# Chunked tanh recurrence feeding a top-two mixture-of-experts layer

A Trainium2 kernel in Tile, and a series of changes to it. Each change is traced through the code, then its result is given.

The scan loop `for s in range(S0, 64)` advances the recurrence on TensorE, VectorE and ScalarE, and a table of fractional steps (`at`, `run`) weaves routing work between its matmuls. Routing handles 16 tiles of 128 tokens in four groups: logits, the two best experts, slot positions summed in `pos_ps`, and a token table summed in `inv_ps`, while `rows_out` stores each group's rows to `rows_d`. The expert loop then walks `steps`, eight per unit: `front` forms the gate and up products, `gate` applies Silu and splits the result, and `back` multiplies by the down weights and scatter-adds into `out`. Weights arrive through three `raw` slots, are split into high and low parts piece by piece (by `first_weights` for the first expert, under `split_at` for the later ones), and live in two slots per tag of `wpool`. The framework derives the waits from the order in which the code names reads and writes, and flags checked at the end select fallbacks for overflowing experts or chunk starts that did not converge.

## The inputs

The reference program's inputs, by name, type and shape:

~~~text
x: float32 [2, 1024, 256]
cond_1024: float32 [2, 256]
L0_cond_Wx: float32 [256, 256]
L0_cond_Wh: float32 [256, 256]
L0_cond_b: float32 [256]
L0_ffn_gate_w: float32 [8, 256]
L0_ffn_wg: float32 [8, 1024, 256]
L0_ffn_wu: float32 [8, 1024, 256]
L0_ffn_wd: float32 [8, 256, 1024]
~~~

## The kernel

This version passes the check below. Parts that the changes do not touch are left out, as marked.

~~~python
from contextlib import ExitStack
import concourse.bass as bass
import concourse.tile as tile
from concourse import mybir
from concourse.bass import ds
from concourse._compat import with_exitstack
F32 = mybir.dt.float32
F32R = mybir.dt.float32r
F16 = mybir.dt.float16
I32 = mybir.dt.int32
U32 = mybir.dt.uint32
AF = mybir.ActivationFunctionType
ALU = mybir.AluOpType
AX = mybir.AxisListType
PSUM = bass.MemoryType.PSUM
DRAM = bass.MemoryType.DRAM
P = 128
D = 256
NT = 2048
L = 16
R = 16
E = 8
FF = 1024
NIC = FF // P
SPE = NT // P
MT = 4
CAPS = (640, 608, 544, 480, 480, 480)
FIRST = 2
TAIL = 2
ROW = D + E
S0 = 8
S16 = 28
GRP = 4
NA = 8
ET = 2
TOL = 2.0**-18
# ... lines 37 to 39 left out
    def __init__(self, tc, engine):
        self.tc, self.engine = tc, engine
    def __getattr__(self, name):
        f = getattr(self.engine, name)
        return lambda *a, **k: self.tc.keep_in_program_order(f(*a, **k))
@with_exitstack
def rnn_moe(ctx, tc, xT, xrows, h0T, Wx, Wh, b, gw, W, out):
# ... lines 47 to 49 left out
    cst = ctx.enter_context(tc.tile_pool(name="cst", bufs=1))
    dram = ctx.enter_context(tc.tile_pool(name="dram", bufs=1, space=DRAM))
    ov = ctx.enter_context(tc.tile_pool(name="ov", bufs=1))
    wctx = ctx.enter_context(ExitStack())
    rows_d = dram.tile([NT, ROW], F32, name="rows_d")
    ig = cst.tile([P, 2, P + E], F32, name="ig")
    ident = cst.tile([P, P], F32, name="ident")
    iota_i = cst.tile([P, P], I32, name="iota_i")
    iota_f = cst.tile([P, P], F32, name="iota_f")
    part_i = cst.tile([P, R], I32, name="part_i")
    tokp1 = cst.tile([P, R], F32, name="tokp1")
    tok16 = cst.tile([P, R, 2], F16, name="tok16")
    iota16 = cst.tile([P, P], F16, name="iota16")
    trash = cst.tile([P, E * SPE // MT, MT], F32, name="trash").rearrange("p a b -> p (a b)")
    trash_i = cst.tile([P, E * SPE // MT, MT], I32, name="trash_i")
    upper = cst.tile([P, P], F16, name="upper")
    ones16 = cst.tile([P, P], F16, name="ones16")
    base = cst.tile([P, E], F16, name="base")
    keyc = cst.tile([P, E], F32, name="keyc")
    most = cst.tile([P, E, SPE], F32, name="most")
# ... lines 70 to 90 left out
    def thresholds():
        pool.tensor_scalar(most, iota_f[:, 0:SPE].unsqueeze(1).to_broadcast([P, E, SPE]), float(P), None, ALU.mult)
        caps = CAPS + (MT * P,) * FIRST
        for cap in dict.fromkeys(caps):
            k, n, full = caps.index(cap), caps.count(cap), cap // P
            pool.memset(most[:, k : k + n, 0:full], 2.0**20)
            if cap % P:
                pool.memset(most[:, k : k + n, full : full + 1], float(cap))
    pl = Pools()
    def open_pools(c):
        pl.wpool = c.enter_context(tc.tile_pool(name="wpool", bufs=2))
        pl.rawp = c.enter_context(tc.tile_pool(name="rawp", bufs=3))
        pl.hidp = c.enter_context(tc.tile_pool(name="hidp", bufs=4))
        pl.gp = c.enter_context(tc.tile_pool(name="gp", bufs=13))
        pl.pgu = c.enter_context(tc.tile_pool(name="pgu", bufs=4, space=PSUM))
        pl.ptp = c.enter_context(tc.tile_pool(name="ptp", bufs=2, space=PSUM))
        pl.py = c.enter_context(tc.tile_pool(name="py", bufs=1, space=PSUM))
    def open_late_pools(c):
        pl.yp = c.enter_context(tc.tile_pool(name="yp", bufs=4))
        pl.exp_ = c.enter_context(tc.tile_pool(name="extra", bufs=2))
    open_pools(wctx)
    rt = wctx.enter_context(tc.tile_pool(name="rt", bufs=2))
    def pgu_tile():
        return pl.pgu.tile([P, 512], F32, name="pgu_t", tag="pgu")
    def ptr_tile():
        return pl.ptp.tile([P, 512], F32, name="ptr", tag="ptr")
    def y_tile(i):
        return pl.py.tile([P, 512], F32, name=f"yb{i}")
    def raw_tile():
        return pl.rawp.tile([P, 2048], F32, name="raw", tag="raw")
    def split_tiles():
        t = {}
        for nm in ("gu_g", "gu_u"):
            t[nm] = [pl.wpool.tile([P, 2, FF], F32R, name=f"{nm}{i}", tag=f"{nm}{i}") for i in range(2)]
        t["d"] = [pl.wpool.tile([P, NIC, D], F32R, name=f"wd{i}", tag=f"wd{i}") for i in range(2)]
        return t
    def flat(t):
        return t.rearrange("p a c -> p (a c)")
    NAMES = ("gu_g", "gu_u", "d")
    def split_piece(t, raws, n):
        c, o = n // 2, n % 2 * 1024
        hi, lo = (flat(v)[:, o : o + 1024] for v in t[NAMES[c]])
        raw = raws[c][:, o : o + 1024]
        act.copy(hi, raw)
        return lambda: vec.tensor_tensor(lo, raw, hi.bitcast(F32), ALU.subtract)
    inv = cst.tile([P, P], F32, name="inv")
    gidx = cst.tile([P, P], I32, name="gidx")
    sidx = cst.tile([P, P], I32, name="sidx")
    flags = cst.tile([P, 3], F32, name="flags")
    flags_i = cst.tile([P, 3], I32, name="flags_i")
    inv_e = cst.tile([P, ET], F32, name="inv_e")
    def gather_index(gi, v):
        vec.tensor_scalar(gi, v, -1.0, 0.0, ALU.add, ALU.max)
    def scatter_index(si, v, e_):
        vec.scalar_tensor_tensor(e_, v, 0.0, trash[:, 0 : v.shape[1]], ALU.is_equal, ALU.mult)
        vec.scalar_tensor_tensor(si, v, -1.0, e_, ALU.add, ALU.add)
# ... lines 147 to 151 left out
    pl.xp = wctx.enter_context(tc.tile_pool(name="xp", bufs=2))
    def token_parts(pool, n):
        return [pool.tile([P, 2, n * P], F32R, name=f"{nm}{n}") for nm in ("xhi", "xlo")]
    def transpose_tokens(x, tiles, which, ks, pt=None):
        n = len(ks) * len(which) * P
        pt = ptr_tile()[:, 0:n] if pt is None else pt[:, 0:n]
        pt = pt.rearrange("p (k i c) -> p k i c", k=len(ks), i=len(which))
        for m, k in enumerate(ks):
            for j, i in enumerate(which):
                pe(nc.tensor.transpose(pt[:, m, j, :], tiles[i][:, k * (P + E) : k * (P + E) + P], ident))
        c = slice(which[0] * P, (which[-1] + 1) * P)
        kk = slice(ks[0], ks[-1] + 1)
        pf = pt.rearrange("p k i c -> p k (i c)")
        hi, lo = (t[:, kk, c] for t in x)
        act.copy(hi, pf)
        vec.tensor_tensor(lo, pf, hi.bitcast(F32), ALU.subtract)
    c1 = wctx.enter_context(ExitStack())
    rp = c1.enter_context(tc.tile_pool(name="rp", bufs=1))
    hp = c1.enter_context(tc.tile_pool(name="hp", bufs=3))
    rows2 = ov.tile([P, GRP * ROW], F32, name="rows2")
    wx = rp.tile([P, 2, D], F32, name="wx")
    wh = rp.tile([P, 2, D], F32, name="wh")
    bs = rp.tile([P, 2], F32, name="bs")
    h0 = rp.tile([P, 2, 2], F32, name="h0")
    zl = cst.tile([P, P], F32, name="zl")
    warm = rt.tile([P, 1], F32, name="warm")
    vec.memset(zl, 0.0)
    def load_x(eng, a, c):
        for k in range(2):
            eng.dma_start(xs[k][:, a:c], xT[k * P : (k + 1) * P, a:c])
    nc.sync.dma_start(wx, Wx.rearrange("(k p) h -> p k h", p=P))
    load_x(act, 1024, 1280)
    nc.sync.dma_start(bs, b.rearrange("(j p) -> p j", p=P))
    act.activation(warm, zl[:, 0:1], AF.Tanh)
    for c in range(4):
        constants(c)
    load_x(nc.sync, 1280, 1536)
    nc.sync.dma_start(h0, h0T.rearrange("(k p) b -> p k b", p=P))
    nc.sync.dma_start(wh, Wh.rearrange("(k p) h -> p k h", p=P))
    for a, c in ((1536, 2048), (0, 512), (512, 1024)):
        load_x(nc.sync, a, c)
    gwv = gw.rearrange("(k p) e -> p k e", p=P)
    nc.sync.dma_start(ig[:, 0, P : P + E], gwv[:, 0, :])
    nc.sync.dma_start(ig[:, 1, 0:E], gwv[:, 1, :])
    def start_output():
        nc.sync.dma_start(out[0:NT, :], xrows)
        nc.sync.dma_start(out[NT : NT + MT * P, :], xrows[0 : MT * P, :])
    wh16 = rp.tile([P, 2, D], F16, name="wh16")
    wxs = [rp.tile([P, 2, D], F32R, name=f"wx{i}") for i in range(2)]
# ... lines 201 to 204 left out
    xw = [
        pl.hidp.tile([P, 512], F32R, name=nm, tag=nm).bitcast(F32).rearrange("p (j i t) -> p j i t", j=2, i=2)
# ... lines 207 to 212 left out
    def fl(t):
        return t.rearrange("p b q -> p (b q)")
    def bq(t):
        return t.rearrange("p (b q) -> p b q", b=2)
# ... lines 217 to 221 left out
    def x_first(i):
        r = S0 + i
        pt = ptr_tile()[:, 0 : 2 * P].rearrange("p (j t) -> p j t", j=2)
        for j in range(2):
            for k in range(2):
                pe(nc.tensor.matmul(pt[:, j, :], lhsT=wx[:, k, j * P : (j + 1) * P], rhs=xs[k][:, r * P : (r + 1) * P], start=(k == 0), stop=(k == 1)))
        vec.tensor_tensor(xw[r // 2][:, :, i, :], pt, bs.unsqueeze(2).to_broadcast([P, 2, P]), ALU.add)
    def x_split(n, k, eng, low=pool):
        m = order[n]
        hi, lo = (t[:, k, :] for t in xparts[n % 2])
        x = xs[k][:, m * 2 * P : (m + 1) * 2 * P]
        (act.copy if eng is act else eng.tensor_copy)(hi, x)
        low.tensor_tensor(lo, x, hi.bitcast(F32), ALU.subtract)
    def x_product(n, j):
        m = order[n]
        pt = ptr_tile()[:, 0 : 2 * P]
        ops = [(wxs[a][:, k, j * P : (j + 1) * P], xparts[n % 2][c][:, k, :]) for k in range(2) for a, c in ((0, 0), (1, 0), (0, 1))]
        for i, (l, r) in enumerate(ops):
            pe(nc.tensor.matmul(pt, lhsT=l, rhs=r, start=(i == 0), stop=(i == len(ops) - 1)))
        return pt
    def x_store(n, j, pt):
        vec.tensor_scalar(xw[order[n]][:, j].rearrange("p i t -> p (i t)"), pt, bs[:, j : j + 1], None, ALU.add)
    def seed(s, fresh=None):
        sh = 3 - s // L
        r = s % L
        for j in range(2):
            to = bq(acc[s % 2][j])[:, :, sh:64]
            if j == 1 and fresh is not None:
                vec.tensor_scalar(to, bq(fresh[:, r % 2 * P : (r % 2 + 1) * P])[:, :, 0 : 64 - sh], bs[:, j : j + 1], None, ALU.add)
            else:
                copy = act.copy if j == 1 and s >= 50 else vec.tensor_copy
                copy(to, bq(xw[r // 2][:, j, r % 2, :])[:, :, 0 : 64 - sh])
    early_tiles, late_tiles = [], []
    NO = len(CAPS)
    NS = -(-max(CAPS) // P)
    valid = ov.tile([P, E, SPE], F32, name="valid")
    key = ov.tile([P, E], F32, name="key")
    cnt = ov.tile([P, E], F32, name="cnt")
    ohk = ov.tile([P, E, E], F32, name="ohk")
    place = ov.tile([P, E, E], F32, name="place")
    rk = ov.tile([P, E], F32, name="rk")
    eid = ov.tile([P, E], F32, name="eid")
    eid_i = ov.tile([P, E], I32, name="eid_i")
    slot5 = ov.tile([P, NO, NS, E], F32, name="slot5")
    slots = ov.tile([P, NO * NS], F32, name="slots")
    gi5 = ov.tile([P, NO * NS], I32, name="gi5")
    si5 = ov.tile([P, NO * NS], I32, name="si5")
    gap = ov.tile([P, 1], F32, name="gap")
    eq = ov.tile([P, NO * NS], F32, name="eq")
    sel = ov.tile([P, R, E], F16, name="sel")
    hot_space = spare[1].bitcast(F16)
    groups = []
    for g in range(R // GRP):
        o = (g % 2) * 4 * GRP * P
        gr = {"r0": g * GRP, "n": GRP}
        space = rows2 if g == 2 else xs[g % 3 % 2][:, 0 : GRP * ROW]
        gr["rows"] = space.rearrange("p (i c) -> p i c", c=ROW)
        gr["am"], gr["bv"] = (hot_space[:, o + c * 2 * GRP * P : o + (c + 1) * 2 * GRP * P].rearrange("p (i m) -> p i m", m=P) for c in range(2))
        groups.append(gr)
    def route_tile(gr, r):
        i = r - gr["r0"]
        if i == 0:
            gr["mx"] = rt.tile([P, gr["n"], 8], F32, name="mx")
            gr["mi"] = rt.tile([P, gr["n"], 8], U32, name="mi")
        pt = ptr_tile()[:, 0:ROW]
        for k in range(2):
            pe(nc.tensor.matmul(pt[:, k * P : (k + 1) * P + E], lhsT=hall[k][:, r, :], rhs=ig[:, k, :], start=(k == 0), stop=(k == 1), skip_group_check=True))
        act.copy(gr["rows"][:, i, :], pt)
    def route_max(gr, r):
        i = r - gr["r0"]
        lg = gr["rows"][:, i, P : P + E]
        vec.max(gr["mx"][:, i, :], lg)
        vec.max_index(gr["mi"][:, i, :], gr["mx"][:, i, :], lg)
    def route_choice(gr):
        n = gr["n"]
        gr["oh"] = oh = rt.tile([P, n, 2, E], F32, name="oh")
        vec.tensor_tensor(
            oh,
            iota_f[:, 0:E].unsqueeze(1).unsqueeze(1).to_broadcast([P, n, 2, E]),
            gr["mi"][:, :, 0:2].unsqueeze(3).to_broadcast([P, n, 2, E]),
            ALU.is_equal,
        )
        vec.tensor_tensor(sel[:, gr["r0"] : gr["r0"] + n, :], oh[:, :, 0, :], oh[:, :, 1, :], ALU.add)
        gr["dl"] = dl = rt.tile([P, n], F32, name="dl")
        vec.tensor_tensor(dl, gr["mx"][:, :, 1], gr["mx"][:, :, 0], ALU.subtract)
    def rows_out(gr, cs):
        a, b = gr["r0"] * P, (gr["r0"] + gr["n"]) * P
        for o, e in cs:
            nc.sync.dma_start(rows_d[a:b, o:e].rearrange("(i p) c -> p i c", p=P), gr["rows"][:, :, o:e])
    def route_exp(gr):
        gr["ex"] = rt.tile([P, gr["n"]], F32, name="ex")
        act.activation(gr["ex"], gr["dl"], AF.Exp)
    def route_position(gr):
        n, r0 = gr["n"], gr["r0"]
        w = n + 1
        ops = [(ones16, base.unsqueeze(1).to_broadcast([P, w, E]), pos_ps), (upper, sel[:, r0 : r0 + n, :], pos_ps[:, 0:n, :])]
        for r in range(r0 + n):
            m = max(0, r - r0 + 1)
            ops.append((ones16, sel[:, r : r + 1, :].to_broadcast([P, w - m, E]), pos_ps[:, m:w, :]))
        for m, (l, x, o) in enumerate(ops):
            pe(nc.tensor.matmul(
                o.rearrange("p i e -> p (i e)"), lhsT=l, rhs=x,
                start=(m == 0), stop=(m == len(ops) - 1), skip_group_check=True))
    def route_code(gr):
        n = gr["n"]
        rows = route_rows(gr)
        tmp = rt.tile([P, n, 2, E], F32, name="tmp")
        next(rows)
        vec.tensor_tensor(tmp, gr["oh"], pos_ps[:, 0:n, :].unsqueeze(2).to_broadcast([P, n, 2, E]), ALU.mult)
        code = rt.tile([P, n, 2], F32, name="code")
        next(rows)
        vec.tensor_reduce(code, tmp, AX.X, ALU.add)
        next(rows, None)
        big = 1.5 * 2.0**23 * P
        vv = rt.tile([P, n, 2], F32, name="vv")
        vec.tensor_scalar(vv, code, 0.5 - P / 2, big, ALU.add, ALU.add)
        gr["v"] = v = rt.tile([P, 2 * n, 2], F16, name="v")
        twice = lambda t: t.rearrange("p i c -> p (i c)").unsqueeze(2).to_broadcast([P, 2 * n, 2])
        vec.tensor_scalar(v, twice(vv), -big, 1.0 / P, ALU.add, ALU.mult)
        gr["m"] = m = rt.tile([P, 2 * n, 2], F16, name="m")
        vec.scalar_tensor_tensor(m, v, -float(P), twice(code), ALU.mult, ALU.add)
    def early_gap():
        vec.tensor_scalar(gap, pos_ps[:, GRP, 0:1], -1.0 / P, float(ET), ALU.mult, ALU.add)
        vec.tensor_scalar(base[:, 0:1], gap, 0.0, None, ALU.max)
    def route_onehot(gr, part):
# ... lines 347 to 357 left out
    def route_slots(gr, i):
        for c in range(2):
            first = gr["r0"] + i == 0 and c == 0
            last = gr["r0"] + i == R - 1 and c == 1
            pe(nc.tensor.matmul(inv_ps, lhsT=gr["am"][:, 2 * i + c, :], rhs=gr["bv"][:, 2 * i + c, :], start=first, stop=last, skip_group_check=True))
    def route_rows(gr):
        n, ex = gr["n"], gr["ex"]
        sm = rt.tile([P, n], F32, name="sm")
        vec.tensor_scalar(sm, ex, 1.0, None, ALU.add)
        yield
        pr = rt.tile([P, n, 2], F32, name="pr")
        vec.reciprocal(pr[:, :, 0], sm)
        yield
        vec.tensor_tensor(pr[:, :, 1], ex, pr[:, :, 0], ALU.mult)
        ohp = rt.tile([P, n, 2, E], F32, name="ohp")
        pool.tensor_tensor(ohp, gr["oh"], pr.unsqueeze(3).to_broadcast([P, n, 2, E]), ALU.mult)
        pool.tensor_tensor(gr["rows"][:, :, P : P + E], ohp[:, :, 0, :], ohp[:, :, 1, :], ALU.add)
    def gather(idx, rows=rows_d):
        xg = pl.gp.tile([P, ROW], F32, name="xg")
        nc.gpsimd.indirect_dma_start(
            out=xg, out_offset=None, in_=rows[:, :],
            in_offset=bass.IndirectOffsetOnAxis(ap=idx, axis=0),
        )
        return xg
    def scatter(idx, y):
        return nc.gpsimd.indirect_dma_start(
            out=out[:, :], out_offset=bass.IndirectOffsetOnAxis(ap=idx, axis=0),
            in_=y, in_offset=None, compute_op=ALU.add,
        )
    def early_slots():
        gather_index(gidx[:, 0:ET], inv_ps[:, 0:ET])
        vec.tensor_copy(inv_e, inv_ps[:, 0:ET])
        eq_e = rt.tile([P, ET], F32, name="eq_e")
        scatter_index(sidx[:, 0:ET], inv_e, eq_e)
        early_tiles.extend(gather(gidx[:, i : i + 1], rows_d[0 : NA * P, :]) for i in range(ET))
    x4 = token_parts(pl.xp, MT)
    def early_turn():
        transpose_tokens(x4, early_tiles, range(ET), [0, 1], pgu_tile())
    def all_slots():
        n = SPE * (FIRST - 1) + MT
        gather_index(gidx[:, ET:n], inv_ps[:, ET:n])
        vec.tensor_copy(inv, inv_ps)
        late_tiles.extend(gather(gidx[:, i : i + 1]) for i in range(ET, MT))
        vec.scalar_tensor_tensor(key, pos_ps[:, GRP, :], 8.0, keyc, ALU.mult, ALU.subtract)
        vec.scalar_tensor_tensor(cnt, iota_f[:, 0:E], -float(P * SPE), pos_ps[:, GRP, :], ALU.mult, ALU.add)
        scatter_index(sidx[:, ET:n], inv[:, ET:n], eq[:, 0 : n - ET])
    def expert_order():
        row = lambda t: t.unsqueeze(1).to_broadcast([P, E, E])
        col = lambda t: t.unsqueeze(2).to_broadcast([P, E, E])
        vec.tensor_tensor(place, row(key), col(key), ALU.is_gt)
        vec.tensor_reduce(rk, place, AX.X, ALU.add)
        vec.tensor_tensor(ohk, row(rk), col(iota_f[:, 0:E]), ALU.is_equal)
        yield
        vec.tensor_tensor(place, ohk, row(iota_f[:, 0:E]), ALU.mult)
        vec.tensor_reduce(eid, place, AX.X, ALU.add)
        vec.tensor_copy(eid_i, eid)
        yield
        vec.tensor_tensor(place, ohk, row(cnt), ALU.mult)
        vec.tensor_reduce(cnt, place, AX.X, ALU.add)
        vec.tensor_tensor(valid, cnt.unsqueeze(2).to_broadcast([P, E, SPE]), most, ALU.is_gt)
        yield
        sh = [P, NO, NS, E]
        of = inv.rearrange("p (e j) -> p j e", e=E)[:, 0:NS, :]
        vec.tensor_tensor(slot5, of.unsqueeze(1).to_broadcast(sh), ohk[:, 0:NO, :].unsqueeze(2).to_broadcast(sh), ALU.mult)
        vec.tensor_reduce(slots.rearrange("p (k j) -> p k j", k=NO), slot5, AX.X, ALU.add)
        yield
        sv = slots.rearrange("p (k j) -> p k j", k=NO)
        vec.scalar_tensor_tensor(sv, valid[:, 0:NO, 0:NS], 0.0, sv, ALU.is_equal, ALU.mult)
        gather_index(gi5, slots)
        scatter_index(si5, slots, eq)
        yield
        vec.tensor_reduce(flags[:, 1:2], valid, AX.XY, ALU.add)
    first_raws = [{}, {}]
    def first_load(e, c):
        first_raws[e][c] = raw_tile()
        nc.sync.dma_start(first_raws[e][c], W[e][:, c * 2048 : (c + 1) * 2048])
    def first_weights(c, o):
        hi, lo = (flat(v) for v in w_first[NAMES[c]])
        raw = first_raws[0][c]
        cc = slice(o, o + 512)
        if c == 0:
            pool.tensor_copy(hi[:, cc], raw[:, cc])
        else:
            act.copy(hi[:, cc], raw[:, cc])
        (pool if c == 0 else vec).tensor_tensor(lo[:, cc], raw[:, cc], hi[:, cc].bitcast(F32), ALU.subtract)
    df = ov.tile([P, 2, 2, 63], F32, name="df")
    def chunk_starts():
        for k in range(2):
            vec.tensor_tensor(df[:, k], inj[47][0][:, k, :, 1:64], bq(hall[k][:, L - 1, :])[:, :, 0:63], ALU.subtract)
    todo = {}
    def at(step, f, *args):
        todo.setdefault(step, []).append(lambda: f(*args))
    def run(step):
        for t in sorted(t for t in todo if t <= step):
            for f in todo.pop(t):
                f()
    for c in range(3):
        at(16 + c, first_load, 0, c)
        at(36 + 4 * c, first_load, 1, c)
        for o in range(4):
            at((22, 29, 37)[c] + 2 * o, first_weights, c, 512 * o)
    at(28, start_output)
    at(40, thresholds)
    maxima = {r: r + 49.5 for r in range(R)}
    maxima.update({9: 59.5, 10: 60.6, 11: 61, 12: 62.2, 13: 62.3, 14: 64.05, 15: 64.06})
    for g, gr in enumerate(groups):
        for r in range(gr["r0"], gr["r0"] + gr["n"]):
            at(r + 49, route_tile, gr, r)
            at(maxima[r], route_max, gr, r)
    def group(g, choice, exp, position, code, hot, slots):
        gr = groups[g]
        at(choice, route_choice, gr)
        at(exp, route_exp, gr)
        at(choice + 0.1, rows_out, gr, ((0, P), (P + E, ROW)))
        at(position, route_position, gr)
        at(code, route_code, gr)
        at(code, rows_out, gr, ((P, P + E),))
        for part, t in enumerate(hot):
            at(t, route_onehot, gr, part)
        for i in range(gr["n"]):
            at(slots, route_slots, gr, i)
    group(0, 52.5, 52.6, 53.5, 53.5, (54, 54, 55), 56.5)
    group(1, 56.5, 56.6, 57.5, 57.5, (58, 58, 58), 59.9)
    at(58.1, early_gap)
    at(60, early_slots)
    group(2, 61, 61.1, 62, 62, (62.4, 64.1, 64.1), 65.12)
    at(63.5, early_turn)
    group(3, 64.07, 64.08, 65.1, 65.13, (65.2, 65.3, 66.3), 67.65)
    at(64.09, act.activation, warm, zl[:, 0:1], AF.Silu)
    at(67.65, all_slots)
    at(68.6, chunk_starts)
    inj = {}
    for s, q in ((15, 2), (31, 1), (47, 0)):
        t = (rp if q else ov).tile([P, 2, 2, 64], F16 if s + 1 < S16 else F32, name=f"inj{s}")
        inj[s] = (t, q)
        if q:
            nc.gpsimd.memset(t[:, :, :, 0:q], 0.0)
        for k in range(2):
            nc.gpsimd.tensor_copy(t[:, k, :, q], h0[:, k, :])
    vec.tensor_copy(flat(wxs[0]), flat(wx))
    vec.tensor_tensor(flat(wxs[1]), flat(wx), flat(wxs[0]).bitcast(F32), ALU.subtract)
# ... lines 499 to 506 left out
    for s in range(S0, 64):
        if s > S0:
            blocks = [(0, 0), (1, 0), (0, 1), (1, 1)] if s % 2 == 0 else [(0, 0), (0, 1), (1, 0), (1, 1)]
            w = wh16 if s < S16 else wh
            for i, (j, k) in enumerate(blocks):
                if i == 2:
                    run(s - 0.5)
# ... lines 514 to 532 left out
        else:
            half = s + 1 < S16
            t = hp.tile([P, 2, 2, 64], F16 if half else F32, name="h16" if half else "h32")
# ... lines 536 to 543 left out
        if s + 2 < 64:
            seed(s + 2, late and late[2])
        if late:
            x_store(*late)
# ... lines 548 to 555 left out
    okm = ov.tile([P, 1], F32, name="okm")
    okh = ov.tile([P, 1], F16, name="okh")
    def starts_flag(ps):
        pe(nc.tensor.matmul(ps, lhsT=ones16, rhs=okh, start=True, stop=True))
        vec.tensor_scalar(flags[:, 0:1], ps, P - 0.5, None, ALU.is_lt)
        vec.tensor_tensor(flags[:, 2:3], flags[:, 0:1], flags[:, 1:2], ALU.add)
        vec.tensor_copy(flags_i, flags)
    def starts_check():
        vec.tensor_tensor(df, df, df, ALU.mult)
        vec.tensor_scalar(df, df, TOL * TOL, None, ALU.is_le)
        vec.tensor_reduce(okm, df, AX.XYZ, ALU.min)
        vec.tensor_copy(okh, okm)
    def loop_tile(pool, rank, kth):
        hit = pool.tile([P, E, SPE], F32, name="hit")
        ht = pool.tile([P, SPE], F32, name="ht")
        hk = pool.tile([P, E], F32, name="hk")
        he = pool.tile([P, E, E], F32, name="he")
        oh = pool.tile([P, E], F32, name="ooh")
        oe = pool.tile([P, 1], F32, name="oe")
        oe_i = pool.tile([P, 1], I32, name="oe_i")
        oinv = pool.tile([P, 1], F32, name="oinv")
        oeq = pool.tile([P, 1], F32, name="oeq")
        gi = pool.tile([P, 1], I32, name="ogidx")
        si = pool.tile([P, 1], I32, name="osidx")
# ... lines 580 to 593 left out
    with ExitStack() as c2:
        open_late_pools(c2)
        def products(lhs_rhs, pt=None):
            if pt is None:
                pt = pgu_tile()
            for i, j in ((0, 0), (1, 0), (0, 1)):
                for n, (a, b) in enumerate(lhs_rhs):
                    pe(nc.tensor.matmul(
                        pt, lhsT=a[i], rhs=b[j],
                        start=(i + j + n == 0), stop=(j == 1 and n == len(lhs_rhs) - 1), skip_group_check=True))
            return pt
        def gated(pg, pu, between=lambda: None):
            g = pl.hidp.tile([P, 512], F32, name="g", bufs=2)[:, 0 : pg.shape[1]]
            act.activation(g, pg, AF.Silu)
            vec.tensor_tensor(g, g, pu, ALU.mult)
            between()
            return g
        def halves(src, space=None):
            n = src.shape[1]
            if space is None:
                hh = pl.hidp.tile([P, 512], F32R, name="hh")
                hl = pl.hidp.tile([P, 512], F32R, name="hl")[:, 0:n] if 2 * n > 512 else hh[:, n : 2 * n]
            else:
                hh, hl = space[:, 0:512], space[:, 512 : 512 + n]
            hh = hh[:, 0:n]
            act.copy(hh, src)
            vec.tensor_tensor(hl, src, hh.bitcast(F32), ALU.subtract)
            return hh, hl
        def pick(ts, k, c):
            return [t[:, k, c] for t in ts]
        class Job:
            def __init__(j, e=None, k=None, ids=None):
                j.e, j.k, j.ids = e, k, ids
                j.w, j.raws = None, {}
            def load(j, c):
                if c == 0:
                    if j.e is not None:
                        j.src = W[j.e]
                    else:
                        e = nc.values_load(j.ids, engines=[mybir.EngineType.SP], min_val=0, max_val=E - 1)
                        j.src = W[ds(e, 1)].rearrange("a p c -> p (a c)")
                j.raws[c] = raw_tile()
                nc.sync.dma_start(j.raws[c], j.src[:, c * 2048 : (c + 1) * 2048])
            def piece(j, n, after=None):
                if n == 0:
                    j.w = split_tiles()
                low = split_piece(j.w, j.raws, n)
                def rest():
                    low()
                    if after is not None and n % 2 == 1:
                        after.load(n // 2)
                return rest
        class Unit:
            def __init__(u, job, t0=0, cols=0, tiles=None, tab=None):
                u.job, u.tab, u.main = job, tab, cols > 0
                u.tiles = [] if tiles is None else tiles
                u.t0, u.cols, u.nt = t0, cols or P, max(1, -(-cols // P))
                u.width = [min(P, u.cols - i * P) for i in range(u.nt)]
                u.steps = NIC if u.main else 2
                u.hid, u.x, u.added = {}, None, []
                u.banks = lambda: [y_tile(i) for i in range(1 if u.nt <= 2 else 2)]
            def gather(u):
                if u.main:
                    e, k = u.job.e, u.job.k
                    o, gi, si = (e * SPE, gidx, sidx) if k is None else (k * NS, gi5, si5)
                    sl = [slice(o + i, o + i + 1) for i in range(u.t0, u.t0 + u.nt)]
                    u.idx = [si[:, c] for c in sl]
                    if not u.tiles:
                        u.tiles.extend(gather(gi[:, c]) for c in sl)
                    if k is None:
                        u.comb = [t[:, P + e : P + e + 1] for t in u.tiles]
                    return
                gi, si = u.tab[:2]
                u.idx = [si]
                u.tiles = [gather(gi)]
            def weigh(u, oh):
                t = pl.exp_.tile([P, MT, E], F32, name="cmt")
                for i, x in enumerate(u.tiles):
                    pe(nc.vector.tensor_tensor(t[:, i, :], x[:, P : P + E], oh, ALU.mult))
                cm = pl.exp_.tile([P, MT], F32, name="cm")
                pe(nc.vector.tensor_reduce(cm[:, 0 : u.nt], t[:, 0 : u.nt, :], AX.X, ALU.add))
                u.comb = [cm[:, i : i + 1] for i in range(u.nt)]
            def turn(u):
                if u.x is None:
                    u.x = token_parts(pl.xp, MT) if u.main else token_parts(pl.exp_, 1)
                if u.nt == 2:
                    transpose_tokens(u.x, u.tiles, range(2), [0, 1])
                elif u.nt == 1:
                    transpose_tokens(u.x, u.tiles, [0], [0, 1])
                else:
                    for k in range(2):
                        transpose_tokens(u.x, u.tiles, range(u.nt), [k])
                if not u.main:
                    u.weigh(u.tab[3])
                elif u.job.k is not None:
                    u.weigh(ohk[:, u.job.k, :])
            def front(u, s):
# ... lines 691 to 706 left out
            def gate(u, s, between=lambda: None):
                u.hid[s] = gated(*u.hid[s], between)
                if u.main:
                    space = None
                    if u is units[-1] and s >= TAIL + 2:
                        if s % 2 == 0:
                            u.space = pl.rawp.tile([P, 2048], F32R, name="hid", tag="raw")
                        space = u.space[:, s % 2 * 1024 : (s % 2 + 1) * 1024]
                    u.hid[s] = halves(u.hid[s], space)
            def middle(u, s):
                if not u.main:
                    pt = ptr_tile()
                    for i in range(4):
                        c = slice(i * P, (i + 1) * P)
                        pe(nc.tensor.transpose(pt[:, c], u.hid[s][:, c], ident))
                    u.hid[s] = halves(pt)
            def back(u, s, which=range(4), before_rows=lambda: None):
                if s == 0:
                    ys = [t.rearrange("p (m d) -> p m d", d=D) for t in u.banks()]
                    per = -(-u.nt // len(ys))
                    u.y = [(ys[i // per][:, i % per, :], i % per == 0) for i in range(u.nt)]
                h = u.hid[s]
                wd = u.job.w["d"]
                for i in range(u.nt if u.main else 4):
                    if i not in which:
                        continue
                    ic, m = (s, i) if u.main else (4 * s + i, 0)
                    yt, first = u.y[m]
                    w = u.width[m]
                    for n, (a, b) in enumerate(((0, 0), (0, 1), (1, 0))):
                        pe(nc.tensor.matmul(
                            yt[0:w, :], lhsT=h[a][:, i * P : i * P + w], rhs=wd[b][:, ic, :],
                            start=(ic == 0 and first and n == 0), stop=(ic == NIC - 1 and n == 2), skip_group_check=True))
                if s == u.steps - 1:
                    before_rows()
                    for i in range(u.nt):
                        if i not in which:
                            continue
                        w = u.width[i]
                        y = pl.yp.tile([P, D], F32, name="y")[0:w, :]
                        act.activation(y, u.y[i][0][0:w, :], AF.Copy, scale=u.comb[i][0:w, :])
                        ins = scatter(u.idx[i][0:w, :], y).ins
                        for o in u.added:
                            tc.declare_no_dep(ins, o, reason="a unit's tiles add to different rows")
                        u.added.append(ins)
        jobs = [Job(e=e) for e in range(FIRST)] + [Job(k=k, ids=eid_i[0:1, k : k + 1]) for k in range(NO)]
        units = [Unit(jobs[0], cols=ET * P, tiles=early_tiles), Unit(jobs[0], t0=ET, cols=(MT - ET) * P, tiles=late_tiles)]
        units[0].gather()
        units[0].banks = lambda: [pgu_tile()]
        jobs[0].w = w_first
        jobs[1].raws = first_raws[1]
        for i in range(2):
            units[i].x = [t[:, :, i * ET * P : (i + 1) * ET * P] for t in x4]
        units.append(Unit(jobs[1], cols=MT * P))
        for k, cap in enumerate(CAPS):
            cut = 2 * P if cap > MT * P else 0
            if cut:
                units.append(Unit(jobs[FIRST + k], cols=cut))
            units.append(Unit(jobs[FIRST + k], t0=cut // P, cols=cap - cut))
        units[-1].banks = lambda: [y_tile(0), ptr_tile(), y_tile(1), ptr_tile()]
        steps = [(i, s) for i, u in enumerate(units) for s in range(u.steps)]
        split_at = {}
        for j in range(len(jobs) - 1):
            two = sum(u.job is jobs[j] for u in units) > 1
            for n, m in enumerate((2, 3, 4, 6, 7) if not two else (5, 7, 10, 11, 12, 15) if j == 0 else (3, 4, 7, 10, 12, 15)):
                split_at[j, m] = j + 1, n
            if not two:
                split_at[j + 1, 0] = j + 1, 5
        order_ops = expert_order()
        def shut(n):
            u, s, j, m = step_of(n)
            low = []
            if (j, m) in split_at:
                to, p = split_at.pop((j, m))
                u.gate(s, lambda: low.append(jobs[to].piece(p, jobs[to + 1] if to + 1 < len(jobs) else None)))
            else:
                u.gate(s)
            for f in low:
                f()
        def step_of(n):
            i, s = steps[n]
            u = units[i]
            return u, s, jobs.index(u.job), s + (NIC if i and units[i - 1].job is u.job else 0)
        run(64)
        run(64.1)
        for n in range(len(steps)):
            i, s = steps[n]
            u = units[i]
            u.front(s)
            run(64 + n + 0.15)
# ... lines 797 to 801 left out
            run(64 + n + 0.3)
            if n == 16:
                starts_check()
            elif n == 20:
                next(order_ops, None)
                starts_flag(ptr_tile()[:, 0:1])
            if s == (6 if i == 0 else 5) and i + 1 < len(units):
                if i == 0:
                    units[1].gather()
                    units[2].gather()
                units[i + 1].turn()
            for _ in range({4: 1, 6: 1, 8: 2, 9: 1}.get(n, 0)):
                next(order_ops)
            if i > 0 and s == 2 and i + 2 < len(units):
                units[i + 2].gather()
            if n < len(steps) - NIC + TAIL + 2:
                for late in {2: (), 3: (0,), 4: (1, 2)}.get(n, (n - 2,) if n > 4 else ()):
                    v, t = steps[late]
                    units[v].back(t)
            run(64 + n + 0.6)
        assert not split_at
        for t, some in ((0, range(TAIL, NIC - 1)), (1, range(TAIL, NIC - 3)), (0, (NIC - 1,)), (1, range(NIC - 3, NIC))):
            for i in some:
                u.back(i, (t,))
        special = []
        flag = lambda: special.append(nc.values_load(flags_i[0:1, 2:3], min_val=0, max_val=E * SPE + 1))
        for t in range(2, MT):
            for i in range(TAIL, NIC):
                u.back(i, (t,), *((flag,) if (t, i) == (MT - 1, NIC - 1) else ()))
    wctx.close()
    with tc.If(special[0] > 0):
        more = nc.values_load(flags_i[0:1, 1:2], min_val=0, max_val=E * SPE)
        with tc.If(more > 0), ExitStack() as c3:
            open_pools(c3)
            open_late_pools(c3)
            kc = pl.exp_.tile([P, 1], F32, name="kc", bufs=1)
            rank = pl.exp_.tile([P, E, SPE], F32, name="rank", bufs=1)
# ... lines 839 to 841 left out
            with tc.For_i(0, more, 1):
# ... lines 843 to 845 left out
                u = Unit(job, tab=tab)
                u.gather()
                for c in range(3):
                    job.load(c)
                for n in range(6):
                    job.piece(n)()
                u.turn()
                for s in range(2):
                    u.front(s)
# ... lines 855 to 862 left out
def stepwise(ctx, tc, xT, xrows, h0T, Wx, Wh, b, W, out, ig, iota_f):
    nc = tc.nc
    fp = ctx.enter_context(tc.tile_pool(name="fp", bufs=1))
    fw = ctx.enter_context(tc.tile_pool(name="fw", bufs=2))
    pa = ctx.enter_context(tc.tile_pool(name="pa", bufs=2, space=PSUM))
    xs = fp.tile([P, 2, NT], F32, name="fxs")
    wx = fp.tile([P, 2, D], F32, name="fwx")
    wh = fp.tile([P, 2, D], F32, name="fwh")
    bs = fp.tile([P, 2], F32, name="fbs")
    xw = fp.tile([P, 2, R, 2, 64], F32, name="fxw")
    hall = fp.tile([P, 2, R, 2, 64], F32, name="fhall")
    hs = fp.tile([P, 2, R, 2], F32, name="fhs")
    yacc = fp.tile([P, R, D], F32, name="fyacc")
    nc.sync.dma_start(xs, xT.rearrange("(k p) t -> p k t", p=P))
    nc.sync.dma_start(wx, Wx.rearrange("(k p) h -> p k h", p=P))
    nc.sync.dma_start(wh, Wh.rearrange("(k p) h -> p k h", p=P))
    nc.sync.dma_start(bs, b.rearrange("(j p) -> p j", p=P))
    nc.sync.dma_start(hs[:, :, R - 1, :], h0T.rearrange("(k p) b -> p k b", p=P))
    nc.sync.dma_start(yacc, xrows.rearrange("(r p) d -> p r d", p=P))
    for j in range(2):
        for g in range(4):
            pt = pa.tile([P, 512], F32, name="fpt")
# ... lines 885 to 887 left out
    with tc.For_i(0, 64, 1) as q:
        xq = fw.tile([P, 2, R, 2], F32, name="fxq")
        nc.vector.tensor_copy(xq, xw[:, :, :, :, ds(q, 1)].rearrange("p j r b o -> p j r (b o)"))
        for r in range(R):
            pt = pa.tile([P, 2, 2], F32, name="fph")
# ... lines 893 to 895 left out
            pre = fw.tile([P, 2, 2], F32, name="fpre")
# ... lines 897 to 900 left out
    comb = fp.tile([P, R, E], F32, name="fcomb")
    for r in range(R):
        lg = fw.tile([P, E], F32, name="flg")
        pt = pa.tile([P, E], F32, name="fpl")
# ... lines 905 to 907 left out
        mx = fw.tile([P, 8], F32, name="fmx")
        mi = fw.tile([P, 8], U32, name="fmi")
        mif = fw.tile([P, 2], F32, name="fmif")
# ... lines 911 to 913 left out
        pr = fw.tile([P, 4], F32, name="fpr")
# ... lines 915 to 919 left out
        oh = fw.tile([P, 2, E], F32, name="foh")
# ... lines 921 to 923 left out
    ec = fp.tile([P, 1], F32, name="fec")
    nc.vector.memset(ec, -1.0)
    with tc.For_i(0, E, 1) as e:
        w = fp.tile([P, 3 * NT], F32, name="fw_e")
        nc.sync.dma_start(w, W[ds(e, 1)].rearrange("a p c -> p (a c)"))
        nc.vector.tensor_scalar(ec, ec, 1.0, None, ALU.add)
        ohe = fw.tile([P, E], F32, name="fohe")
        nc.vector.tensor_scalar(ohe, iota_f[:, 0:E], ec, None, ALU.is_equal)
        cw = fw.tile([P, R, E], F32, name="fcw")
        nc.vector.tensor_tensor(cw, comb, ohe.unsqueeze(1).to_broadcast([P, R, E]), ALU.mult)
        ce = fw.tile([P, R], F32, name="fce")
        nc.vector.tensor_reduce(ce, cw, AX.X, ALU.add)
        for g in range(4):
            hid = fw.tile([P, NIC, 512], F32, name="fhid")
            for ic in range(NIC):
                gu = []
                for m in range(2):
                    pt = pa.tile([P, 512], F32, name="fpt")
# ... lines 942 to 947 left out
            for i in range(4):
                r = 4 * g + i
                pt = pa.tile([P, D], F32, name="fpy")
# ... lines 951 to 955 left out
_INS = ["xT", "xrows", "h0T", "Wx", "Wh", "b", "gw", "W"]
def kernel(x, cond_1024, L0_cond_Wx, L0_cond_Wh, L0_cond_b, L0_ffn_gate_w, L0_ffn_wg, L0_ffn_wu, L0_ffn_wd):
# ... lines 958 to 978 left out
    for name in _INS:
        a = _np.ascontiguousarray(ins[name])
        arrays[f"in_{name}_dram"] = a
        args.append(nc.dram_tensor(f"in_{name}_dram", a.shape, _mybir.dt.from_np(a.dtype), kind="ExternalInput").ap())
    out = nc.dram_tensor("out_0_dram", (NT + MT * P, D), _mybir.dt.float32, kind="ExternalOutput").ap()
# ... lines 984 to 989 left out
~~~

## The check

Each version is built for the chip and then run in the instruction-level simulator with its race detector on. The run must end, and the outputs must be finite and agree with the reference within bounds. A version can fail by a data race (a PSUM bank conflict among them), a semaphore race, a deadlock, NaN or inf, wrong values, a read of memory that it has not written, or a refusal by the build. The simulator fills memory that was never written with NaN and refuses most reads of bytes that still belong to an earlier tile. Tile gives a tile its slot at its first write; tiles of one tag take their slots in the order in which the code first writes them, while other ready work may be reordered; a deadlock over slots is found when the kernel is built.

## Change 1, to the kernel above

~~~diff
--- before.py
+++ after.py
@@ -372,10 +372,10 @@
         ohp = rt.tile([P, n, 2, E], F32, name="ohp")
         pool.tensor_tensor(ohp, gr["oh"], pr.unsqueeze(3).to_broadcast([P, n, 2, E]), ALU.mult)
         pool.tensor_tensor(gr["rows"][:, :, P : P + E], ohp[:, :, 0, :], ohp[:, :, 1, :], ALU.add)
-    def gather(idx, rows=rows_d):
+    def gather(idx):
         xg = pl.gp.tile([P, ROW], F32, name="xg")
         nc.gpsimd.indirect_dma_start(
-            out=xg, out_offset=None, in_=rows[:, :],
+            out=xg, out_offset=None, in_=rows_d[:, :],
             in_offset=bass.IndirectOffsetOnAxis(ap=idx, axis=0),
         )
         return xg
@@ -389,7 +389,7 @@
         vec.tensor_copy(inv_e, inv_ps[:, 0:ET])
         eq_e = rt.tile([P, ET], F32, name="eq_e")
         scatter_index(sidx[:, 0:ET], inv_e, eq_e)
-        early_tiles.extend(gather(gidx[:, i : i + 1], rows_d[0 : NA * P, :]) for i in range(ET))
+        early_tiles.extend(gather(gidx[:, i : i + 1]) for i in range(ET))
     x4 = token_parts(pl.xp, MT)
     def early_turn():
         transpose_tokens(x4, early_tiles, range(ET), [0, 1], pgu_tile())
@@ -810,7 +810,7 @@
                     units[1].gather()
                     units[2].gather()
                 units[i + 1].turn()
-            for _ in range({4: 1, 6: 1, 8: 2, 9: 1}.get(n, 0)):
+            for _ in range({6: 1, 8: 2, 9: 2}.get(n, 0)):
                 next(order_ops)
             if i > 0 and s == 2 and i + 2 < len(units):
                 units[i + 2].gather()
~~~

The change lets the early gathers name all of `rows_d` as their source instead of its first `NA * P` rows, and starts `expert_order` at a later step. Two things are to be checked: whether every row of `rows_d` that an early gather reads has been written by then, and whether `eid_i` is written before the `values_load` in `jobs[2].load` reads it.

`early_slots` stands at step 60, when only groups 0 and 1 have run `route_slots` (56.5 and 59.9). `gather_index` forms `max(v - 1, 0)`, so the early indices lie in rows 0 to 1023. The `rows_out` calls of these groups stand at 52.6, 53.5, 56.6 and 57.5 and cover columns 0–127, 136–263 and 128–135, all 264 of `ROW`. Every fetched row is written; the wider source only makes the later transfers of groups 2 and 3 wait for the gathers.

`split_at[0, 7]` holds piece 1 of `jobs[1]`. Since 1 is odd, its `rest` calls `jobs[2].load(0)`, whose `values_load` reads `eid_i[0:1, 0:1]`. The only writer is `vec.tensor_copy(eid_i, eid)` in the second segment of `expert_order`. The map `{6: 1, 8: 2, 9: 2}` resumes the generator once at n = 6, not at 7, and enters that segment in iteration 8, below `run(64 + n + 0.3)`.

The piece rides on step 7's gate, ahead of that segment. The read is recorded first, so the copy waits for the read and nothing makes the read wait. SP takes an expert number from bytes nobody wrote.

Verdict: it reads memory that it has not written, or goes out of bounds.

Result: the version read memory that it had not written, or went out of bounds.

~~~text
RuntimeError: Attempt to read data for sbuf tensor eid_i_203 (id: 64) accessed memory that's uninitialized
~~~

## Change 2, to the kernel above

~~~diff
--- before.py
+++ after.py
@@ -251,7 +251,7 @@
             else:
                 copy = act.copy if j == 1 and s >= 50 else vec.tensor_copy
                 copy(to, bq(xw[r // 2][:, j, r % 2, :])[:, :, 0 : 64 - sh])
-    early_tiles, late_tiles = [], []
+    early_tiles, late_tiles, early_gathers = [], [], []
     NO = len(CAPS)
     NS = -(-max(CAPS) // P)
     valid = ov.tile([P, E, SPE], F32, name="valid")
@@ -374,10 +374,12 @@
         pool.tensor_tensor(gr["rows"][:, :, P : P + E], ohp[:, :, 0, :], ohp[:, :, 1, :], ALU.add)
     def gather(idx, rows=rows_d):
         xg = pl.gp.tile([P, ROW], F32, name="xg")
-        nc.gpsimd.indirect_dma_start(
+        ins = nc.gpsimd.indirect_dma_start(
             out=xg, out_offset=None, in_=rows[:, :],
             in_offset=bass.IndirectOffsetOnAxis(ap=idx, axis=0),
         )
+        if rows is not rows_d:
+            early_gathers.append(ins)
         return xg
     def scatter(idx, y):
         return nc.gpsimd.indirect_dma_start(
@@ -459,7 +461,7 @@
     at(28, start_output)
     at(40, thresholds)
     maxima = {r: r + 49.5 for r in range(R)}
-    maxima.update({9: 59.5, 10: 60.6, 11: 61, 12: 62.2, 13: 62.3, 14: 64.05, 15: 64.06})
+    maxima.update({5: 55, 9: 59.5, 10: 60.6, 11: 61, 12: 62.2, 13: 62.3, 14: 64.05, 15: 64.06})
     for g, gr in enumerate(groups):
         for r in range(gr["r0"], gr["r0"] + gr["n"]):
             at(r + 49, route_tile, gr, r)
@@ -477,15 +479,15 @@
         for i in range(gr["n"]):
             at(slots, route_slots, gr, i)
     group(0, 52.5, 52.6, 53.5, 53.5, (54, 54, 55), 56.5)
-    group(1, 56.5, 56.6, 57.5, 57.5, (58, 58, 58), 59.9)
+    group(1, 56.5, 56.6, 57.5, 57.5, (58, 58, 58), 60.1)
     at(58.1, early_gap)
-    at(60, early_slots)
+    at(60.2, early_slots)
     group(2, 61, 61.1, 62, 62, (62.4, 64.1, 64.1), 65.12)
     at(63.5, early_turn)
-    group(3, 64.07, 64.08, 65.1, 65.13, (65.2, 65.3, 66.3), 67.65)
+    group(3, 64.07, 64.08, 65.1, 65.13, (65.2, 65.3, 66.3), 68.55)
     at(64.09, act.activation, warm, zl[:, 0:1], AF.Silu)
-    at(67.65, all_slots)
-    at(68.6, chunk_starts)
+    at(68.55, all_slots)
+    at(70.6, chunk_starts)
     inj = {}
     for s, q in ((15, 2), (31, 1), (47, 0)):
         t = (rp if q else ov).tile([P, 2, 2, 64], F16 if s + 1 < S16 else F32, name=f"inj{s}")
@@ -768,9 +770,9 @@
         split_at = {}
         for j in range(len(jobs) - 1):
             two = sum(u.job is jobs[j] for u in units) > 1
-            for n, m in enumerate((2, 3, 4, 6, 7) if not two else (5, 7, 10, 11, 12, 15) if j == 0 else (3, 4, 7, 10, 12, 15)):
+            for n, m in enumerate((2, 3, 4, 6, 7) if not two else (8, 10, 12, 14, 15) if j == 0 else (3, 4, 7, 10, 12, 15)):
                 split_at[j, m] = j + 1, n
-            if not two:
+            if j == 0 or not two:
                 split_at[j + 1, 0] = j + 1, 5
         order_ops = expert_order()
         def shut(n):
@@ -805,19 +807,21 @@
             elif n == 20:
                 next(order_ops, None)
                 starts_flag(ptr_tile()[:, 0:1])
-            if s == (6 if i == 0 else 5) and i + 1 < len(units):
-                if i == 0:
-                    units[1].gather()
-                    units[2].gather()
+            if n == 5:
+                units[1].gather()
+                units[2].gather()
+            if i > 0 and s == 5 and i + 1 < len(units):
                 units[i + 1].turn()
-            for _ in range({4: 1, 6: 1, 8: 2, 9: 1}.get(n, 0)):
+            for _ in range({6: 1, 7: 1, 9: 2, 11: 1}.get(n, 0)):
                 next(order_ops)
-            if i > 0 and s == 2 and i + 2 < len(units):
+            if i > 0 and s == (3 if i == 1 else 2) and i + 2 < len(units):
                 units[i + 2].gather()
             if n < len(steps) - NIC + TAIL + 2:
                 for late in {2: (), 3: (0,), 4: (1, 2)}.get(n, (n - 2,) if n > 4 else ()):
                     v, t = steps[late]
                     units[v].back(t)
+            if n == 6:
+                units[1].turn()
             run(64 + n + 0.6)
         assert not split_at
         for t, some in ((0, range(TAIL, NIC - 1)), (1, range(TAIL, NIC - 3)), (0, (NIC - 1,)), (1, range(NIC - 3, NIC))):
~~~

The change moves the slot stages, `chunk_starts`, `expert_order`, some gathers and `units[1].turn`, respaces the weight pieces of `jobs[1]`, and collects the early gathers in an unused list. Two things are to be checked: whether `gi5`, `si5` and `eid_i` are written before `units[3].gather` and `jobs[2].load` read them, and whether all six pieces of `jobs[1]` are written before the products that read them.

`all_slots`, now at 68.55, runs in `run(64 + n + 0.6)` of n = 4 and writes `key` and `cnt`. The map `{6: 1, 7: 1, 9: 2, 11: 1}` then places the segment that copies `eid_i` at n = 7 and the one that writes `gi5` and `si5` at n = 11. `units[3].gather` is called for i = 1, s = 3, which is n = 11, below the generator loop in the same body. `jobs[2].load(0)` follows piece 1 at key (0, 10), three steps after `eid_i`. Each read is recorded behind its write and waits for it.

Pieces 0 to 5 of `jobs[1]` sit at steps 8, 10, 12, 14, 15 and, through `split_at[1, 0]`, 16. Pieces 0 to 3 are the gate and up weights, and `units[2]` begins at n = 16. Pieces 4 and 5 are `ic` 0–3 and 4–7 of the down weights; `back` reaches `ic` 0 at n = 18 and `ic` 4 at n = 22. The three `raw` slots free in turn, because each load of `jobs[2]` follows the odd piece that ends one raw's use. `units[1].turn` at n = 6 follows `all_slots` and precedes `front` of `units[1]` at n = 8; `chunk_starts` at 70.6 also runs at n = 6, before piece 0.

Verdict: it passes the check.

Result: the version passed the check.

## Change 3, on top of change 2

~~~diff
--- before.py
+++ after.py
@@ -307,7 +307,10 @@
     def rows_out(gr, cs):
         a, b = gr["r0"] * P, (gr["r0"] + gr["n"]) * P
         for o, e in cs:
-            nc.sync.dma_start(rows_d[a:b, o:e].rearrange("(i p) c -> p i c", p=P), gr["rows"][:, :, o:e])
+            ins = nc.sync.dma_start(rows_d[a:b, o:e].rearrange("(i p) c -> p i c", p=P), gr["rows"][:, :, o:e])
+            if gr is groups[2]:
+                for g in early_gathers:
+                    tc.add_manual_dep(ins.ins, g.ins.name, mybir.DependencyInfo(mybir.DependencyClass.Sync, mybir.DependencyReason.SCHED_ONLY), reason="transfers one by one")
     def route_exp(gr):
         gr["ex"] = rt.tile([P, gr["n"]], F32, name="ex")
         act.activation(gr["ex"], gr["dl"], AF.Exp)
@@ -461,7 +464,7 @@
     at(28, start_output)
     at(40, thresholds)
     maxima = {r: r + 49.5 for r in range(R)}
-    maxima.update({5: 55, 9: 59.5, 10: 60.6, 11: 61, 12: 62.2, 13: 62.3, 14: 64.05, 15: 64.06})
+    maxima.update({9: 59.5, 10: 60.6, 11: 61, 12: 62.2, 13: 62.3, 14: 64.05, 15: 64.06})
     for g, gr in enumerate(groups):
         for r in range(gr["r0"], gr["r0"] + gr["n"]):
             at(r + 49, route_tile, gr, r)
~~~

The change adds a scheduling dependency between each `rows_out` transfer of group 2 and every gather in `early_gathers`, and returns `route_max` of row 5 to its default step. Two things are to be checked: whether the new edges leave an order in which `early_turn` and group 2's transfers can all complete, and whether `gr["mx"]` and `gr["mi"]` of group 1 are complete before `route_choice` reads them.

`early_gathers` receives two entries, because only `early_slots` passes `rows_d[0 : NA * P, :]`. They are recorded at step 60.2; group 2's transfers come at 61.1 (two) and 62 (one), giving six edges, each attached to a transfer and naming a gather already recorded. The gathers need `gidx` from `inv_ps` after groups 0 and 1, and rows 0 to 1023 of `rows_d`. They need nothing of group 2, whose transfers fill rows 1024 to 1535 from `rows2`. No path therefore leads from a transfer back to a gather. `early_turn` at 63.5 needs the gathered tiles and not the transfers, so both can finish.

Group 1 owns rows 4 to 7. `route_tile` runs for them at 53, 54, 55 and 56, and `route_max` at 53.5, 54.5, 55.5 and 56.5. `route_choice` also has step 56.5, and `run` executes a step's list in registration order. The loop over `groups` registers `route_max` for row 7 before any call of `group`, so all four slices of `gr["mx"]` and `gr["mi"]` are written ahead of their readers, and the recorded edges make those readers wait.

Verdict: it passes the check.

Result: the version passed the check.

## Change 4, on top of change 3

~~~diff
--- before.py
+++ after.py
@@ -464,7 +464,7 @@
     at(28, start_output)
     at(40, thresholds)
     maxima = {r: r + 49.5 for r in range(R)}
-    maxima.update({9: 59.5, 10: 60.6, 11: 61, 12: 62.2, 13: 62.3, 14: 64.05, 15: 64.06})
+    maxima.update({5: 55, 9: 59.5, 10: 60.6, 11: 61, 12: 62.2, 13: 62.3, 14: 64.05, 15: 64.06})
     for g, gr in enumerate(groups):
         for r in range(gr["r0"], gr["r0"] + gr["n"]):
             at(r + 49, route_tile, gr, r)
@@ -482,15 +482,15 @@
         for i in range(gr["n"]):
             at(slots, route_slots, gr, i)
     group(0, 52.5, 52.6, 53.5, 53.5, (54, 54, 55), 56.5)
-    group(1, 56.5, 56.6, 57.5, 57.5, (58, 58, 58), 60.1)
+    group(1, 56.5, 56.6, 57.5, 57.5, (58, 58, 58), 59.9)
     at(58.1, early_gap)
-    at(60.2, early_slots)
+    at(60, early_slots)
     group(2, 61, 61.1, 62, 62, (62.4, 64.1, 64.1), 65.12)
     at(63.5, early_turn)
-    group(3, 64.07, 64.08, 65.1, 65.13, (65.2, 65.3, 66.3), 68.55)
+    group(3, 64.07, 64.08, 65.1, 65.13, (65.2, 65.3, 66.3), 67.65)
     at(64.09, act.activation, warm, zl[:, 0:1], AF.Silu)
-    at(68.55, all_slots)
-    at(70.6, chunk_starts)
+    at(67.65, all_slots)
+    at(68.6, chunk_starts)
     inj = {}
     for s, q in ((15, 2), (31, 1), (47, 0)):
         t = (rp if q else ov).tile([P, 2, 2, 64], F16 if s + 1 < S16 else F32, name=f"inj{s}")
~~~

The change returns group 1's and group 3's `route_slots`, `early_slots`, `all_slots` and `chunk_starts` to earlier steps and puts `route_max` of row 5 at 55. Two things are to be checked: whether `inv_ps` holds every contribution that `early_slots` and `all_slots` need when they read it, and whether `chunk_starts` reads `inj[47]` and `hall` while they hold the final states.

`route_slots` issues two matmuls per tile into `inv_ps`: eight per group, `start` only on the first of all 32. Groups 0 and 1 issue theirs at 56.5 and 59.9, so 16 are recorded before `early_slots` at 60 reads columns 0 and 1. The Trainium skill, "PSUM — Partial Sum Buffer", states that hardware allows a synchronised read of a partial sum inside an accumulation group, and every `route_slots` matmul here passes `skip_group_check=True`. Groups 2 and 3 follow at 65.12 and 67.65. `all_slots` shares 67.65, but `group(3, ...)` registers its four calls earlier, and a step's list runs in order; all 32 contributions precede its reads. Both run in n = 4, before the gathers of n = 5 and the first `expert_order` segment at n = 6.

`chunk_starts` at 68.6 runs at the end of n = 4. The scan loop has issued s = 63 before `run(64)`, and `route_tile` for r = 15 already reads `hall[k][:, r, :]` at step 64, the row `L - 1` compared here. `inj[47]` has q = 0 and so lies in `ov`, outside `rp`. The next `split_tiles()` comes with piece 0 at step 8, after this read.

Verdict: it passes the check.

Result: the version passed the check.

## Change 5, on top of change 3

~~~diff
--- before.py
+++ after.py
@@ -464,7 +464,7 @@
     at(28, start_output)
     at(40, thresholds)
     maxima = {r: r + 49.5 for r in range(R)}
-    maxima.update({9: 59.5, 10: 60.6, 11: 61, 12: 62.2, 13: 62.3, 14: 64.05, 15: 64.06})
+    maxima.update({5: 55, 9: 59.5, 10: 60.6, 11: 61, 12: 62.2, 13: 62.3, 14: 64.05, 15: 64.06})
     for g, gr in enumerate(groups):
         for r in range(gr["r0"], gr["r0"] + gr["n"]):
             at(r + 49, route_tile, gr, r)
@@ -823,8 +823,6 @@
                 for late in {2: (), 3: (0,), 4: (1, 2)}.get(n, (n - 2,) if n > 4 else ()):
                     v, t = steps[late]
                     units[v].back(t)
-            if n == 6:
-                units[1].turn()
             run(64 + n + 0.6)
         assert not split_at
         for t, some in ((0, range(TAIL, NIC - 1)), (1, range(TAIL, NIC - 3)), (0, (NIC - 1,)), (1, range(NIC - 3, NIC))):
~~~

The change removes the call `units[1].turn()` at `n == 6` and puts `route_max` of row 5 at step 55. Two things are to be checked: whether the half of `x4` that `units[1].x` names is written before `units[1].front` reads it, and whether `gr["mx"]` and `gr["mi"]` of group 1 are complete before `route_choice` reads them.

`units[1].x` is `t[:, :, i * ET * P : (i + 1) * ET * P]` with i = 1: columns 256 to 511 of both `x4` tiles. `early_turn` passes `range(ET)`, so `c` in `transpose_tokens` spans tiles 0 and 1 and columns 0 to 255 only. The other half has one writer, `Unit.turn` of `units[1]`. The call left in the loop is `units[i + 1].turn()` under `if i > 0 and s == 5`; its smallest i is 1, so the first unit it turns is `units[2]`, at n = 13, into fresh `token_parts`.

`u.front(s)` reaches `units[1]` at n = 8. `late_tiles` were gathered by `all_slots`, but nothing has transposed them into `xhi4` and `xlo4`. With no writer recorded, no edge holds the product back, and it reads the upper half of `xhi4` unwritten.

Group 1's rows 4 to 7 have `route_max` at 53.5, 55, 55.5 and 56.5, each behind its `route_tile` at 53 to 56. Row 7's entry is registered ahead of `route_choice` at 56.5, so that place holds. The products of 256 token slots are formed from bytes nobody wrote.

Verdict: it reads memory that it has not written, or goes out of bounds.

Result: the version read memory that it had not written, or went out of bounds.

~~~text
RuntimeError: Attempt to read data for sbuf tensor xhi4_211 (id: 72) accessed memory that's uninitialized
~~~

## Change 6, on top of change 3

~~~diff
--- before.py
+++ after.py
@@ -381,8 +381,6 @@
             out=xg, out_offset=None, in_=rows[:, :],
             in_offset=bass.IndirectOffsetOnAxis(ap=idx, axis=0),
         )
-        if rows is not rows_d:
-            early_gathers.append(ins)
         return xg
     def scatter(idx, y):
         return nc.gpsimd.indirect_dma_start(
@@ -464,7 +462,7 @@
     at(28, start_output)
     at(40, thresholds)
     maxima = {r: r + 49.5 for r in range(R)}
-    maxima.update({9: 59.5, 10: 60.6, 11: 61, 12: 62.2, 13: 62.3, 14: 64.05, 15: 64.06})
+    maxima.update({5: 55, 9: 59.5, 10: 60.6, 11: 61, 12: 62.2, 13: 62.3, 14: 64.05, 15: 64.06})
     for g, gr in enumerate(groups):
         for r in range(gr["r0"], gr["r0"] + gr["n"]):
             at(r + 49, route_tile, gr, r)
~~~

The change stops `gather` from appending to `early_gathers`, so `rows_out` loops over an empty list, and puts `route_max` of row 5 at step 55. Two things are to be checked: whether the early gathers and group 2's `rows_out` touch separate rows of `rows_d`, so that they need no mutual order, and whether group 1's `gr["mx"]` and `gr["mi"]` are complete before `route_choice`.

The early gathers name `rows_d[0 : NA * P, :]`, rows 0 to 1023, and their indices come from `inv_ps` when only groups 0 and 1 have contributed, at 56.5 and 60.1, before `early_slots` at 60.2. Group 2 has `r0` = 8, so `rows_out` writes rows 1024 to 1535. The two ranges share no row, and on chip the gathers fill `xg` tiles while the transfers read `rows2`. Neither order can change a byte. The order that matters is against groups 0 and 1: their transfers at 52.6, 53.5, 56.6 and 57.5 are recorded before 60.2 and overlap the gathers' source, so the gathers wait for them. With `early_gathers` empty, the loop in `rows_out` adds nothing.

For group 1, `route_tile` writes rows 4 to 7 at 53, 54, 55 and 56, and `route_max` follows at 53.5, 55, 55.5 and 56.5. Row 5 moves by half a step and stays behind its tile at 54. `route_choice` at 56.5 is registered by `group`, after the loop that registered row 7's `route_max` for the same step. All four slices of `gr["mx"]` and `gr["mi"]` are written before they are read.

Verdict: it passes the check.

Result: the version passed the check.
